# A change to a kernel

A Trainium2 kernel in raw Bass. Each change is traced through the code before it is run; then its result is given, and at the end why.

## The inputs

From the reference program:

~~~python
kernel_name = 'mk_vit_tower_postln_d1_tok_img1024_r4_ba3360'
~~~

The reference program's inputs, by name, type and shape:

~~~text
x: float32 [32, 3, 96, 96]
L0_tok_W: float32 [256, 768]
L0_tok_b: float32 [256]
L0_attn_bv_q: float32 [16, 16]
L0_attn_bv_k: float32 [16, 16]
L0_attn_bv_v: float32 [16, 16]
L0_ffn_gate_w: float32 [8, 256]
L0_ffn_gate_b: float32 [8]
L0_ffn_w1: float32 [8, 256, 352]
L0_ffn_b1: float32 [8, 352]
L0_ffn_w3: float32 [8, 256, 352]
L0_ffn_b3: float32 [8, 352]
L0_ffn_w2: float32 [8, 352, 256]
L0_ffn_b2: float32 [8, 256]
L0_ffn_sw1: float32 [256, 352]
L0_ffn_sb1: float32 [352]
L0_ffn_sw3: float32 [256, 352]
L0_ffn_sb3: float32 [352]
L0_ffn_sw2: float32 [352, 256]
L0_ffn_sb2: float32 [256]
~~~

## The kernel

This version passes the check below. Parts that the changes do not touch are left out, as marked.

~~~python
from contextlib import ExitStack
import concourse.bass as bass
from concourse import mybir
F32 = mybir.dt.float32
BF16 = mybir.dt.bfloat16
I32 = mybir.dt.int32
ALU = mybir.AluOpType
ACT = mybir.ActivationFunctionType
AX = mybir.AxisListType
P = 128
EPS = 1e-5
MASKED = -1e30
def vit_layer(nc, patches_T, tok_wT, tok_b, bq, bk, bv_row, gate_wT, gate_b,
              w1, b1, w3, b3, w2, b2, sw1, sb1, sw3, sb3, sw2, sb2, out):
    K_IN, TOK = patches_T.shape
    D = tok_wT.shape[1]
    IMG = 36
    KC = K_IN // P
    C = D // P
    NH, HD = 16, 16
    HPC = P // HD
    GROUPS = P // 32
    BH = 4
    E, _, HID = w1.shape
    SH = E
    NE = E + 1
    TT = 3 * IMG
    NA = -(-TOK // TT)
    LAST = TOK - (NA - 1) * TT
    CH = 3 * TT
    CHUNKS = [(s, min(CH, TOK - s)) for s in range(0, TOK, CH)]
    NT = TOK // P
    TOP = 2
    R = (TOP * TOK - E) // P + E
    H2 = 2 * HID
    HC = [(s, min(P, HID - s)) for s in range(0, HID, P)]
    NHC = len(HC)
    h1_dram = nc.dram_tensor("h1_rows", (TOK, D), F32).ap()
    y_dram = nc.dram_tensor("y_rows", (R * P, D), F32).ap()
    with ExitStack() as ctx:
        def sb(name, shape, dt=F32):
            return ctx.enter_context(nc.sbuf_tensor(name, shape, dt))
        def sem(name):
            return ctx.enter_context(nc.semaphore(name))
        ident = sb("ident", [P, P])
# ... lines 46 to 49 left out
        before = sb("before", [P, P], BF16)
        ones_bf = sb("ones_bf", [P, P], BF16)
# ... lines 52 to 59 left out
        tri_i = sb("tri_i", [P, E, E])
        half_neg = sb("half_neg", [P, 1])
        eps = sb("eps", [P, 1])
# ... lines 63 to 71 left out
        gwT = sb("gwT", [P, C, E])
        gb = sb("gb", [P, E])
        w13 = sb("w13", [P, C, NE * H2])
        w2s = sb("w2s", [P, NHC, NE * D])
        hT_acc = sb("hT_acc", [P, C * TOK])
        hT = hT_acc[:, :].rearrange("p (c t) -> p c t", c=C)
        acc = hT_acc[:, :].rearrange("p (t d) -> p t d", t=NT)
        htok = sb("htok", [P, NA, D])
        resid = htok
        h1T = sb("h1T", [P, C, TOK])
        gath = sb("gath", [P, KC * TOK])
# ... lines 83 to 105 stand in the diff
            return gath[:, route_at[0] - n:route_at[0]]
        lg = sb("lg", [P, NT, E])
        lmax = sb("lmax", [P, NT])
        lex = sb("lex", [P, NT, E])
        lsum = sb("lsum", [P, NT])
        lrec = sb("lrec", [P, NT])
        probs = sb("probs", [P, NT, E])
        biased = sb("biased", [P, NT, E])
        pair_a = route_f(NT * E * E).rearrange("p (t e j) -> p t e j", t=NT, e=E)
# ... lines 115 to 122 stand in the diff
        cmp_n = sb("cmp_n", [P, E, NT])
        ntile = sb("ntile", [P, E])
        cmp_c = sb("cmp_c", [P, E, E])
        tstart = sb("tstart", [P, E])
        tend = sb("tend", [P, E])
        place = sb("place", [P, NT, E])
        slot_f = sb("slot_f", [P, TOP, NT])
        slot = sb("slot", [P, TOP * NT], I32)
# ... lines 131 to 144 left out
        up1 = sb("up1", [P, HID])
        up3 = sb("up3", [P, HID])
        gated = sb("gated", [P, 2, HID])
        hid = sb("hid", [P, 2, HID])
        hidT = sb("hidT", [P, 2, NHC, P])
        yb = sb("yb", [P, 2, D])
        ps_lo = ctx.enter_context(nc.psum_tensor("ps_lo", [P, 4, 512], F32))
        ps_hi = ctx.enter_context(nc.psum_tensor("ps_hi", [P, 4, 512], F32))
        wT_loaded = sem("wT_loaded")
        small_loaded = sem("small_loaded")
# ... lines 155 to 160 stand in the diff
        consts_ready = sem("consts_ready")
        dve_chain = sem("dve_chain")
        embed_done = sem("embed_done")
        hT_ready = sem("hT_ready")
        q_ready = sem("q_ready")
        scores_done = sem("scores_done")
        sig_done = sem("sig_done")
        tr_done = sem("tr_done")
        v_ready = sem("v_ready")
# ... lines 170 to 173 left out
        mv_ready = sem("mv_ready")
        vareps_ready = sem("vareps_ready")
        rstd_ready = sem("rstd_ready")
        h1_ready = sem("h1_ready")
        h1_stored = sem("h1_stored")
        h1tr_done = sem("h1tr_done")
        h1T_ready = sem("h1T_ready")
        logits_done = sem("logits_done")
        shifted_ready = sem("shifted_ready")
        exp_done = sem("exp_done")
        sel_ready = sem("sel_ready")
        prefix_done = sem("prefix_done")
# ... lines 186 to 189 left out
        xg_loaded = [sem(f"xg_loaded{i}") for i in range(2)]
        xtr_done = sem("xtr_done")
        xT_ready = sem("xT_ready")
        mm1_done = sem("mm1_done")
        up1_ready = sem("up1_ready")
        up3_ready = sem("up3_ready")
        gated_ready = sem("gated_ready")
        hid_ready = sem("hid_ready")
        htr_done = sem("htr_done")
        hidT_ready = sem("hidT_ready")
        mm2_done = sem("mm2_done")
# ... lines 201 to 207 stand in the diff
        mv2_ready = sem("mv2_ready")
# ... lines 209 to 218 stand in the diff
        def shared_tile(n):
            return n if n < SF else n - R
        def small_inputs():
            return [(bias_d[:, :], tok_b), (qk[:, 0, :], bq), (qk[:, 1, :], bk),
                    (vrow[:, :], bv_row.partition_broadcast(P)),
                    (gwT[:, :, :], gate_wT.rearrange("(c p) e -> p c e", p=P)),
                    (gb[:, :], gate_b.partition_broadcast(P))]
        block = ctx.enter_context(nc.Block())
        @block.sync
        def _(sp):
            sp.dma_start(wT[:, :, :], tok_wT.rearrange("(k p) d -> p k d", p=P)).then_inc(wT_loaded, 16)
            for n, (s, m) in enumerate(CHUNKS):
                sp.dma_start(patch[:, :, s:s + m],
                             patches_T[:, s:s + m].rearrange("(k p) t -> p k t", p=P)).then_inc(patch_loaded[n], 16)
# ... lines 233 to 238 stand in the diff
                                 w.rearrange("(c p) n -> p c n", p=P)).then_inc(weights_loaded, 16)
                full_rows = (HID // P) * P
                sp.dma_start(w2s[:, 0:HID // P, e * D:(e + 1) * D],
                             d[0:full_rows, :].rearrange("(c p) n -> p c n", p=P)).then_inc(weights_loaded, 16)
                sp.dma_start(w2s[0:HID - full_rows, NHC - 1, e * D:(e + 1) * D],
                             d[full_rows:HID, :]).then_inc(weights_loaded, 16)
            with sp.Fori(0, NA - 1) as t:
                sp.wait_ge(h1_ready, t + 1)
                sp.dma_start(h1_dram[bass.ds(t * TT, TT), :], htok[0:TT, bass.ds(t, 1), :]).then_inc(h1_stored, 16)
# ... lines 248 to 265 stand in the diff
            with sp.Fori(0, R - 2, 2) as r:
# ... lines 267 to 278 stand in the diff
            def link(ins):
                chain[0] += 1
                ins.then_inc(pool_chain, 1)
                pool.wait_ge(pool_chain, chain[0])
            nc.gpsimd.memset(half_neg[:, :], -0.5)
            nc.gpsimd.memset(eps[:, :], EPS)
# ... lines 285 to 299 left out
                                         compare_op=ALU.is_ge, fill=MASKED, base=0,
                                         pattern=[[-IMG, TT // IMG], [0, IMG]], channel_multiplier=1))
            nc.gpsimd.tensor_copy(ident_bf[:, :], ident[:, :])
# ... lines 303 to 320 stand in the diff
                if r >= 2:
                    pool.wait_ge(xg_loaded[r % 2], 16 * (r // 2))
                    pool.wait_ge(xtr_done, r - 1)
                nc.gpsimd.indirect_dma_start(
                    out=xg[:, r % 2, :], out_offset=None, in_=h1_dram,
                    in_offset=bass.IndirectOffsetOnAxis(ap=idx[:, r:r + 1], axis=0),
# ... lines 327 to 346 stand in the diff
            for n, (s, m) in enumerate(CHUNKS):
                for c in range(C):
                    act.wait_ge(embed_done, C * n + c + 1)
                    nc.scalar.activation(hT[:, c, s:s + m], ps_hi[:, (n % 2) * C + c, 0:m], ACT.Identity,
                                         bias=bias_d[:, c:c + 1]).then_inc(hT_ready, 1)
            def sigmoid(t, u, rows):
                act.wait_ge(scores_done, t + 1)
                if not isinstance(t, int) or t >= 2:
                    act.wait_ge(av_done, t - 1)
                nc.scalar.activation(
                    att[u][0:rows, :, 0:BH * rows], ps_lo[0:rows, :, 0:BH * rows],
                    ACT.Sigmoid).then_inc(sig_done, 1)
            def keep_h1T(t, rows):
                act.wait_ge(h1tr_done, t + 1)
                nc.scalar.activation(h1T[:, :, bass.ds(t * TT, rows)],
                                     ps_hi[:, 3, 0:C * rows].rearrange("p (c t) -> p c t", c=C),
                                     ACT.Copy).then_inc(h1T_ready, 1)
# ... lines 364 to 378 left out
            act.wait_ge(shifted_ready, 1)
            nc.scalar.activation(lex[:, :, :], lg[:, :, :], ACT.Exp).then_inc(exp_done, 1)
            def keep_xT(n, u):
                r = n - SF
                act.wait_ge(xtr_done, r + 1)
                act.wait_ge(mm1_done, n - 1)
                nc.scalar.activation(xT[:, u, :], ps_hi[:, 0, 0:C * P], ACT.Copy).then_inc(xT_ready, 1)
# ... lines 386 to 390 left out
            def keep_hidT(n, u):
                act.wait_ge(htr_done, n + 1)
                if not isinstance(n, int) or n >= 2:
                    act.wait_ge(mm2_done, n - 1)
                nc.scalar.activation(hidT[:, u, 0:NHC - 1, :], ps_hi[:, 1, 0:(NHC - 1) * P], ACT.Copy)
                rows = HC[-1][1]
# ... lines 397 to 408 stand in the diff
                step(n, 0)
                step(n + 1, 1)
            for n in range(LOOP1, NS + 1):
                step(n, n % 2)
        @block.vector
        def _(dve):
            chain = [0]
            def link(ins):
                chain[0] += 1
                ins.then_inc(dve_chain, 1)
                dve.wait_ge(dve_chain, chain[0])
            v = nc.vector
            dve.wait_ge(consts_ready, 1)
# ... lines 422 to 434 left out
            for c in range(C):
                last = v.tensor_scalar(sel_qk[:, c, :], own_head[:, :], sgn_qk[:, c:c + 1], None, ALU.mult)
            link(last)
            def queries(t, u, rows):
                if not isinstance(t, int) or t >= 2:
                    dve.wait_ge(scores_done, t - 1)
                for c in range(C):
                    last = v.tensor_tensor(qx[u][:, c, :, 0:rows],
                                           hT[:, bass.ds(c, 1), bass.ds(t * TT, rows)].broadcast_to([P, HPC, rows]),
                                           sel_qk[:, c, :].unsqueeze(2).broadcast_to([P, HPC, rows]), ALU.mult)
                last.then_inc(q_ready, 1)
            def values(t, u, rows):
# ... lines 447 to 450 left out
                for j in range(2):
                    last = v.tensor_tensor(heads[:, :, 48 * j:48 * j + HD],
# ... lines 453 to 455 left out
                last.then_inc(v_ready, 1)
            def residual(t, u, rows):
# ... lines 458 to 460 left out
                v.tensor_tensor(zT[:, u, 0:C * rows].rearrange("p (c t) -> p c t", c=C),
                                ps_hi[:, 0, 0:C * rows].rearrange("p (c t) -> p c t", c=C),
                                hT[:, :, bass.ds(t * TT, rows)], ALU.add).then_inc(zT_ready, 1)
            def moments(t, u, rows):
                dve.wait_ge(ztr_done, t + 1)
                v.bn_stats(stats[0:rows, u, :], ps_hi[0:rows, 1, 0:D]).then_inc(stats_ready, 1)
                dve.wait_ge(consts_ready, 1)
                dve.wait_ge(stats_ready, t + 1)
                v.bn_aggr(mv[0:rows, u, :], stats[0:rows, u, :]).then_inc(mv_ready, 1)
            def normalise(t, u, rows):
                dve.wait_ge(rstd_ready, t + 1)
                v.tensor_scalar(htok[0:rows, bass.ds(t, 1), :], ps_hi[0:rows, 1, 0:D],
                                mv[0:rows, u, 0:1], rstd[0:rows, u, :], ALU.subtract,
                                ALU.mult).then_inc(h1_ready, 1)
# ... lines 475 to 486 left out
            dve.wait_ge(hT_ready, C * len(CHUNKS))
# ... lines 488 to 491 left out
            with dve.Fori(1, NA - 5, 2) as t:
                tile(t, 1, TT, TT)
                tile(t + 1, 0, TT, TT)
            tile(NA - 4, 1, TT, TT)
            tile(NA - 3, 0, TT, TT, LAST)
            tile(NA - 2, 1, TT, LAST, 0)
# ... lines 498 to 545 stand in the diff
                    dve.wait_ge(hid_ready, n - 1)
                v.tensor_tensor(gated[:, u, :], up1[:, :], up3[:, :], ALU.mult).then_inc(gated_ready, 1)
            def keep_y(n, u):
                dve.wait_ge(mm2_done, n + 1)
                if routed(n):
                    r = n - SF
                    e = dve.value_load(eid[0:1, bass.ds(r, 1)], min_val=0, max_val=E - 1)
                    if not isinstance(n, int) or r >= 2:
                        dve.wait_ge(y_stored[u], r // 2 * 16 if isinstance(n, int) else (r - u) * 8)
                    v.tensor_tensor(yb[:, u, :], ps_hi[:, 3, 0:D], b2b[:, bass.ds(e * D, D)],
# ... lines 556 to 561 stand in the diff
                    if n == 0:
                        dve.wait_ge(resid_loaded, 16)
                    v.tensor_tensor(acc[:, t, :], acc[:, t, :], resid[:, t, :], ALU.add).then_inc(acc_ready, 1)
            def step(n, u):
                if not isinstance(n, int) or n < NS:
                    gate(n, u)
                if not isinstance(n, int) or n >= 2:
                    keep_y(n - 2, u)
            def find_slots():
                dve.wait_ge(prefix_done, 1)
# ... lines 572 to 584 left out
                link(v.tensor_scalar(tstart[:, :], tstart[:, :], float(P), None, ALU.mult))
                link(v.tensor_tensor(place[:, :, :], ps_hi[:, 2, 0:NT * E].rearrange("p (t e) -> p t e", e=E),
                                     tstart[:, :].unsqueeze(1).broadcast_to([P, NT, E]), ALU.add))
                link(v.tensor_tensor(tmp[:, :, :, :], hot[:, :, :, :],
                                     place[:, :, :].unsqueeze(1).broadcast_to([P, TOP, NT, E]), ALU.mult))
                link(v.tensor_reduce(slot_f[:, :, :], tmp[:, :, :, :], AX.X, ALU.add))
                link(v.tensor_copy(slot[:, :], slot_f[:, :, :].rearrange("p k t -> p (k t)")))
                v.tensor_scalar(slot_hi[:, :], slot[:, :], 7, None, ALU.arith_shift_right)
# ... lines 593 to 598 stand in the diff
                link(v.tensor_tensor(in_tile[:, :, :], iota_f[:, 0:R].unsqueeze(1).broadcast_to([P, n, R]),
                                     hi_f[:, :].unsqueeze(2).broadcast_to([P, n, R]), ALU.is_equal))
                v.tensor_scalar(ids[:, :, 0:R], in_tile[:, :, :], part_f[:, :], None, ALU.mult)
                for k in range(TOP):
                    last = v.tensor_tensor(ids[:, k * NT:(k + 1) * NT, R:2 * R], in_tile[:, k * NT:(k + 1) * NT, :],
                                           iota_f[:, 0:NT].unsqueeze(2).broadcast_to([P, NT, R]), ALU.mult)
                last.then_inc(onehot_ready, 1)
            def find_tokens():
                dve.wait_ge(index_done, 1)
                link(v.tensor_copy(idx_f[:, :], ps_hi[:, 2, 0:2 * R]))
# ... lines 609 to 652 stand in the diff
            pe.wait_ge(wT_loaded, 16)
            for n, (s, m) in enumerate(CHUNKS):
                pe.wait_ge(patch_loaded[n], 16)
                if n >= 2:
                    pe.wait_ge(hT_ready, C * (n - 1))
                for c in range(C):
                    for k in range(KC):
                        last = mm(ps_hi[:, (n % 2) * C + c, 0:m], wT[:, k, c * P:(c + 1) * P], patch[:, k, s:s + m],
                                  start=(k == 0), stop=(k == KC - 1))
                    last.then_inc(embed_done, 1)
            def scores(t, rows):
                if not isinstance(t, int) or t >= 1:
                    pe.wait_ge(sig_done, t)
                pe.wait_ge(q_ready, t + 1)
                for b in range(NH // BH):
                    c, h = b * BH // HPC, b * BH % HPC
                    bank = ps_lo[0:rows, b, 0:BH * rows].rearrange("p (h q) -> p h q", h=BH)
                    mm(bank, ident_bf[0:rows, 0:rows],
                       mask_bf[0:rows, 0:rows].unsqueeze(1).broadcast_to([rows, BH, rows]), start=True, stop=False)
                    last = mm(bank, hT[:, c, t * TT:t * TT + rows], qx[t % 2][:, c, h:h + BH, 0:rows],
                              start=False, stop=True)
                last.then_inc(scores_done, 1)
            def to_tokens(t, rows):
                if t >= 1:
                    pe.wait_ge(v_ready, t)
                for c in range(C):
                    last = nc.tensor.transpose(ps_hi[0:rows, 2, c * P:(c + 1) * P], hT[:, c, bass.ds(t * TT, rows)],
                                               ident[:, :])
                last.then_inc(tr_done, 1)
            def attend(t, u, rows):
                pe.wait_ge(sig_done, t + 1)
                pe.wait_ge(v_ready, t + 1)
                if t >= 1:
                    pe.wait_ge(zT_ready, t)
                for c in range(C):
                    for j in range(2):
                        for g in range(GROUPS):
                            h = (c * GROUPS + g) * 2 + j
                            x = h % BH * rows
                            last = mm(ps_hi[32 * g:32 * g + 32, 0, c * rows:(c + 1) * rows],
                                      vt[u][0:rows, h * 32:(h + 1) * 32], att[u][0:rows, h // BH, x:x + rows],
                                      start=(j == 0), stop=(j == 1))
                last.then_inc(av_done, 1)
            def z_transpose(t, u, rows):
                pe.wait_ge(zT_ready, t + 1)
                if t >= 1:
                    pe.wait_ge(h1_ready, t)
                for c in range(C):
                    last = nc.tensor.transpose(ps_hi[0:rows, 1, c * P:(c + 1) * P],
                                               zT[:, u, c * rows:(c + 1) * rows], ident[:, :])
                last.then_inc(ztr_done, 1)
            def h1_transpose(t, rows):
                pe.wait_ge(h1_ready, t + 1)
                if not isinstance(t, int) or t >= 1:
                    pe.wait_ge(h1T_ready, t)
                for c in range(C):
# ... lines 709 to 737 stand in the diff
                if not isinstance(n, int) or r >= 1:
                    pe.wait_ge(xT_ready, r)
                for c in range(C):
                    last = nc.tensor.transpose(ps_hi[:, 0, c * P:(c + 1) * P],
                                               xg[:, u, c * P:(c + 1) * P], ident[:, :])
                last.then_inc(xtr_done, 1)
            def expert_of(n):
                if routed(n):
                    return pe.value_load(eid[0:1, bass.ds(n - SF, 1)], min_val=0, max_val=E - 1)
                return SH
            def up(n, u):
                e = expert_of(n)
                if routed(n):
                    pe.wait_ge(xT_ready, n - SF + 1)
                if not isinstance(n, int) or n >= 2:
                    pe.wait_ge(gated_ready, n - 1)
                for i in range(2):
                    for c in range(C):
                        if routed(n):
                            x = xT[:, u, c * P:(c + 1) * P]
                        else:
                            x = h1T[:, c, shared_tile(n) * P:(shared_tile(n) + 1) * P]
                        last = mm(ps_lo[:, u * 2 + i, 0:HID], x, w13[:, c, bass.ds(e * H2 + i * HID, HID)],
                                  start=(c == 0), stop=(c == C - 1))
                last.then_inc(mm1_done, 1)
            def hid_transpose(n, u):
                pe.wait_ge(hid_ready, n + 1)
                if not isinstance(n, int) or n >= 1:
                    pe.wait_ge(hidT_ready, n)
                for j, (s, m) in enumerate(HC):
                    last = nc.tensor.transpose(ps_hi[0:m, 1, j * P:(j + 1) * P], hid[:, u, s:s + m], ident[:, :])
                last.then_inc(htr_done, 1)
            def down(n, u):
                e = expert_of(n)
                pe.wait_ge(hidT_ready, n + 1)
                if not isinstance(n, int) or n >= 1:
                    pe.wait_ge(y_ready, n)
                for j, (s, m) in enumerate(HC):
                    last = mm(ps_hi[:, 3, 0:D], hidT[0:m, u, j, :], w2s[0:m, j, bass.ds(e * D, D)],
# ... lines 777 to 811 stand in the diff
            for n in range(LOOP1, NS + 2):
                step(n, n % 2)
_IN = ["patches_T", "tok_wT", "tok_b", "bq", "bk", "bv_row", "gate_wT", "gate_b", "w1", "b1", "w3", "b3",
       "w2", "b2", "sw1", "sb1", "sw3", "sb3", "sw2", "sb2"]
def kernel(**inputs):
# ... lines 817 to 820 left out
    B, C, H, W = a["x"].shape
    PS = 16
    h, w = H // PS, W // PS
    D = a["tok_W"].shape[0]
# ... lines 825 to 844 left out
~~~

## The check

Each version is built for the chip and then run in the instruction-level simulator with its race detector on. The run must end, and the outputs must be finite and agree with the reference within bounds. A version can fail by a data race, a semaphore race, a deadlock, NaN or inf, wrong values, a read of memory that it has not written, or a refusal by the build. The simulator fills memory that was never written with NaN and refuses most reads of bytes that still belong to an earlier tile.

## Change 1, to the kernel above

~~~diff
--- before.py
+++ after.py
@@ -83,23 +83,27 @@
         patch = gath[:, :].rearrange("p (k t) -> p k t", k=KC)
         xg = gath[:, 0:2 * D].rearrange("p (u d) -> p u d", u=2)
         yg = gath[:, 0:TOP * NT * D].rearrange("p (t k d) -> p t k d", t=NT, k=TOP)
-        fin = gath[:, TOP * NT * D:(TOP * NT + 3) * D].rearrange("p (u d) -> p u d", u=3)
         QN = C * HPC * TT
         AN = NH * TT
         VN = NH * 32
-        BIAS_N = NE * (H2 + D)
-        scratch = sb("scratch", [P, max(2 * (QN + AN + VN), BIAS_N)])
+        BN = max(2 * (QN + AN + VN), E * H2 + NE * D)
+        scratch = sb("scratch", [P, BN])
+        sb13 = sb("sb13", [P, H2])
         qx = [scratch[:, i * QN:(i + 1) * QN].rearrange("p (c h t) -> p c h t", c=C, h=HPC) for i in range(2)]
         att = [scratch[:, 2 * QN + i * AN:2 * QN + (i + 1) * AN].rearrange("p (b x) -> p b x", b=NH // BH)
                for i in range(2)]
         vt = [scratch[:, 2 * (QN + AN) + i * VN:2 * (QN + AN) + (i + 1) * VN] for i in range(2)]
-        b13 = scratch[:, 0:NE * H2]
-        b2b = scratch[:, NE * H2:BIAS_N]
+        b13 = scratch[:, 0:E * H2]
+        b2b = scratch[:, E * H2:E * H2 + NE * D]
         zT = sb("zT", [P, 2, C * TT])
         stats = sb("stats", [P, 2, 6])
         mv = sb("mv", [P, 2, 2])
         var_eps = sb("var_eps", [P, 2, 1])
         rstd = sb("rstd", [P, 2, 1])
+        stats2 = sb("stats2", [P, NT, 6])
+        mv2 = sb("mv2", [P, NT, 2])
+        var_eps2 = sb("var_eps2", [P, NT])
+        rstd2 = sb("rstd2", [P, NT])
         route_at = [0]
         def route_f(n):
             route_at[0] += n
@@ -115,8 +119,7 @@
         pair_b = route_f(NT * E * E).rearrange("p (t e j) -> p t e j", t=NT, e=E)
         rank = sb("rank", [P, NT, E])
         hot = sb("hot", [P, TOP, NT, E])
-        sel = sb("sel", [P, NT, E], BF16)
-        selcum = sb("selcum", [P, NT + 1, E], BF16)
+        sel = sb("sel", [P, NT + 1, E], BF16)
         rw = sb("rw", [P, TOP, NT])
         tmp = sb("tmp", [P, TOP, NT, E])
         full = sb("full", [P, NT])
@@ -155,6 +158,7 @@
         patch_loaded = [sem(f"patch_loaded{n}") for n in range(len(CHUNKS))]
         weights_loaded = sem("weights_loaded")
         sbias_loaded = sem("sbias_loaded")
+        sb2_loaded = sem("sb2_loaded")
         rbias_loaded = sem("rbias_loaded")
         resid_loaded = sem("resid_loaded")
         pool_chain = sem("pool_chain")
@@ -201,7 +205,7 @@
         y_ready = sem("y_ready")
         acc_ready = sem("acc_ready")
         y_stored = [sem(f"y_stored{i}") for i in range(2)]
-        yg_loaded = [sem(f"yg_loaded{i}") for i in range(3)]
+        yg_loaded = [sem(f"yg_loaded{i}") for i in range(NT)]
         mix0_ready = sem("mix0_ready")
         mix_ready = sem("mix_ready")
         stats2_ready = sem("stats2_ready")
@@ -209,10 +213,11 @@
         vareps2_ready = sem("vareps2_ready")
         rstd2_ready = sem("rstd2_ready")
         final_ready = sem("final_ready")
-        out_stored = [sem(f"out_stored{i}") for i in range(3)]
-        SF = 4
+        out_stored = sem("out_stored")
+        SF = 5
         RL = SF + R
         NS = NT + R
+        BATCHES = [(0, NT - 3), (NT - 3, NT)]
         LOOP0, LOOP1 = SF + 4, SF + 4 + (RL - 1 - SF - 4) // 2 * 2
         def routed(n):
             return not isinstance(n, int) or SF <= n < RL
@@ -233,6 +238,8 @@
                 if n == 0:
                     for dst, src in small_inputs():
                         sp.dma_start(dst, src).then_inc(small_loaded, 16)
+            for i, b in enumerate((sb1, sb3)):
+                sp.dma_start(sb13[:, i * HID:(i + 1) * HID], b.partition_broadcast(P)).then_inc(sbias_loaded, 16)
             for e, (a, c, d) in [(SH, (sw1, sw3, sw2))] + [(e, (w1[e], w3[e], w2[e])) for e in range(E)]:
                 for i, w in enumerate((a, c)):
                     sp.dma_start(w13[:, :, e * H2 + i * HID:e * H2 + (i + 1) * HID],
@@ -248,18 +255,15 @@
             sp.wait_ge(h1_ready, NA)
             sp.dma_start(h1_dram[(NA - 1) * TT:TOK, :], htok[0:LAST, NA - 1, :]).then_inc(h1_stored, 16)
             sp.wait_ge(av_done, NA)
-            for i, b in enumerate((sb1, sb3)):
-                sp.dma_start(b13[:, SH * H2 + i * HID:SH * H2 + (i + 1) * HID],
-                             b.partition_broadcast(P)).then_inc(sbias_loaded, 16)
-            sp.dma_start(b2b[:, SH * D:(SH + 1) * D], sb2.partition_broadcast(P)).then_inc(sbias_loaded, 16)
+            sp.dma_start(b2b[:, SH * D:(SH + 1) * D], sb2.partition_broadcast(P)).then_inc(sb2_loaded, 16)
+            sp.wait_ge(h1_stored, 16 * NA)
+            sp.wait_ge(h1tr_done, NA)
+            sp.dma_start(resid[:, 0:NT, :], h1_dram.rearrange("(t p) d -> p t d", p=P)).then_inc(resid_loaded, 16)
             for i, b in enumerate((b1, b3)):
                 sp.dma_start(b13[:, 0:E * H2].rearrange("p (e x) -> p e x", e=E)[:, :, i * HID:(i + 1) * HID],
                              b.partition_broadcast(P)).then_inc(rbias_loaded, 16)
             sp.dma_start(b2b[:, 0:E * D].rearrange("p (e x) -> p e x", e=E),
                          b2.partition_broadcast(P)).then_inc(rbias_loaded, 16)
-            sp.wait_ge(h1_stored, 16 * NA)
-            sp.wait_ge(h1tr_done, NA)
-            sp.dma_start(resid[:, 0:NT, :], h1_dram.rearrange("(t p) d -> p t d", p=P)).then_inc(resid_loaded, 16)
             def store_y(r, u):
                 sp.wait_ge(y_ready, r + SF + 1)
                 sp.dma_start(y_dram[bass.ds(r * P, P), :], yb[:, u, :]).then_inc(y_stored[u], 16)
@@ -267,12 +271,10 @@
                 store_y(r, 0)
                 store_y(r + 1, 1)
             store_y(R - 1, 0)
-            with sp.Fori(0, NT - 2, 3) as t:
-                for u in range(3):
-                    sp.wait_ge(final_ready, t + u + 1)
-                    sp.dma_start(out[bass.ds((t + u) * P, P), :], fin[:, u, :]).then_inc(out_stored[u], 16)
-            for u in range(3):
-                sp.wait_ge(out_stored[u], 16 * (NT // 3))
+            with sp.Fori(0, NT) as t:
+                sp.wait_ge(final_ready, t + 1)
+                sp.dma_start(out[bass.ds(t * P, P), :], acc[:, bass.ds(t, 1), :]).then_inc(out_stored, 16)
+            sp.wait_ge(out_stored, 16 * NT)
         @block.gpsimd
         def _(pool):
             chain = [0]
@@ -303,18 +305,18 @@
             nc.gpsimd.tensor_copy(ones_bf[:, :], ones_f[:, :])
             nc.gpsimd.tensor_copy(iota_f[:, :], iota_row[:, :])
             link(nc.gpsimd.tensor_copy(part_f[:, :], part[:, :]))
-            nc.gpsimd.memset(selcum[:, 0, :], 0.0).then_inc(consts_ready, 1)
-            def inverse_deviation(t, u, rows, mvs, vareps, done):
-                pool.wait_ge(mvs, t + 1)
+            nc.gpsimd.memset(sel[:, NT, :], 0.0).then_inc(consts_ready, 1)
+            def inverse_deviation(t, u, rows):
+                pool.wait_ge(mv_ready, t + 1)
                 nc.gpsimd.tensor_tensor(var_eps[0:rows, u, :], mv[0:rows, u, 1:2], eps[0:rows, :],
-                                        ALU.add).then_inc(vareps, 1)
-                pool.wait_ge(vareps, t + 1)
+                                        ALU.add).then_inc(vareps_ready, 1)
+                pool.wait_ge(vareps_ready, t + 1)
                 nc.gpsimd.tensor_tensor(rstd[0:rows, u, :], var_eps[0:rows, u, :], half_neg[0:rows, :],
-                                        ALU.pow).then_inc(done, 1)
+                                        ALU.pow).then_inc(rstd_ready, 1)
             with pool.Fori(0, NA - 2, 2) as t:
-                inverse_deviation(t, 0, TT, mv_ready, vareps_ready, rstd_ready)
-                inverse_deviation(t + 1, 1, TT, mv_ready, vareps_ready, rstd_ready)
-            inverse_deviation(NA - 1, 0, LAST, mv_ready, vareps_ready, rstd_ready)
+                inverse_deviation(t, 0, TT)
+                inverse_deviation(t + 1, 1, TT)
+            inverse_deviation(NA - 1, 0, LAST)
             pool.wait_ge(idx_ready, 1)
             pool.wait_ge(h1_stored, 16 * NA)
             for r in range(R):
@@ -327,20 +329,19 @@
                 ).then_inc(xg_loaded[r % 2], 16)
             pool.wait_ge(y_stored[0], 16 * ((R + 1) // 2))
             pool.wait_ge(y_stored[1], 16 * (R // 2))
-            def final_tile(t):
-                inverse_deviation(t, t % 2, P, mv2_ready, vareps2_ready, rstd2_ready)
             for t in range(NT):
-                if t >= 3:
-                    pool.wait_ge(yg_loaded[t % 3], 16 * TOP * (t // 3))
                 for k in range(TOP):
                     nc.gpsimd.indirect_dma_start(
                         out=yg[:, t, k, :], out_offset=None, in_=y_dram,
                         in_offset=bass.IndirectOffsetOnAxis(ap=slot[:, k * NT + t:k * NT + t + 1], axis=0),
-                    ).then_inc(yg_loaded[t % 3], 16)
-                if t >= 3:
-                    final_tile(t - 3)
-            for t in range(NT - 3, NT):
-                final_tile(t)
+                    ).then_inc(yg_loaded[t], 16)
+            for i, (a, b) in enumerate(BATCHES):
+                pool.wait_ge(mv2_ready, b)
+                nc.gpsimd.tensor_tensor(var_eps2[:, a:b], mv2[:, a:b, 1], eps[:, :].broadcast_to([P, b - a]),
+                                        ALU.add).then_inc(vareps2_ready, 1)
+                pool.wait_ge(vareps2_ready, i + 1)
+                nc.gpsimd.tensor_tensor(rstd2[:, a:b], var_eps2[:, a:b], half_neg[:, :].broadcast_to([P, b - a]),
+                                        ALU.pow).then_inc(rstd2_ready, 1)
         @block.scalar
         def _(act):
             act.wait_ge(small_loaded, 16 * len(small_inputs()))
@@ -397,12 +398,14 @@
                 nc.scalar.activation(hidT[0:rows, u, NHC - 1, :], ps_hi[0:rows, 1, (NHC - 1) * P:NHC * P],
                                      ACT.Copy).then_inc(hidT_ready, 1)
             def step(n, u):
-                if not isinstance(n, int) or SF <= n + 1 < RL:
+                if not isinstance(n, int) or SF < n + 1 < RL:
                     keep_xT(n + 1, 1 - u)
                 if not isinstance(n, int) or 1 <= n <= NS:
                     keep_hidT(n - 1, 1 - u)
                 if not isinstance(n, int) or n < NS:
                     silu(n, u)
+                if isinstance(n, int) and n == SF - 1:
+                    keep_xT(SF, SF % 2)
             for n in range(LOOP0):
                 step(n, n % 2)
             with act.Fori(LOOP0, LOOP1 - 1, 2) as n:
@@ -498,48 +501,45 @@
             tile(NA - 1, 0, LAST, 0, 0)
             moments(NA - 1, 0, LAST)
             normalise(NA - 1, 0, LAST)
-            dve.wait_ge(logits_done, 1)
-            link(v.tensor_copy(lg[:, :, :], ps_hi[:, 2, 0:NT * E]))
-            link(v.tensor_reduce(lmax[:, :], lg[:, :, :], AX.X, ALU.max))
-            v.tensor_tensor(lg[:, :, :], lg[:, :, :], lmax[:, :].unsqueeze(2).broadcast_to([P, NT, E]),
-                            ALU.subtract).then_inc(shifted_ready, 1)
-            dve.wait_ge(exp_done, 1)
-            link(v.tensor_reduce(lsum[:, :], lex[:, :, :], AX.X, ALU.add))
-            link(v.reciprocal(lrec[:, :], lsum[:, :]))
-            link(v.tensor_tensor(probs[:, :, :], lex[:, :, :], lrec[:, :].unsqueeze(2).broadcast_to([P, NT, E]),
-                                 ALU.mult))
-            link(v.tensor_tensor(biased[:, :, :], probs[:, :, :], gb[:, :].unsqueeze(1).broadcast_to([P, NT, E]),
-                                 ALU.add))
-            other = biased[:, :, :].unsqueeze(2).broadcast_to([P, NT, E, E])
-            own = biased[:, :, :].unsqueeze(3).broadcast_to([P, NT, E, E])
-            v.tensor_tensor(pair_a[:, :, :, :], other, own, ALU.is_gt)
-            link(v.tensor_tensor(pair_b[:, :, :, :], other, own, ALU.is_equal))
-            link(v.tensor_tensor(pair_b[:, :, :, :], pair_b[:, :, :, :],
-                                 tri_i[:, :, :].unsqueeze(1).broadcast_to([P, NT, E, E]), ALU.mult))
-            link(v.tensor_tensor(pair_a[:, :, :, :], pair_a[:, :, :, :], pair_b[:, :, :, :], ALU.add))
-            link(v.tensor_reduce(rank[:, :, :], pair_a[:, :, :, :], AX.X, ALU.add))
-            for k in range(TOP):
-                v.tensor_scalar(hot[:, k, :, :], rank[:, :, :], float(k), None, ALU.is_equal)
-            link(v.tensor_scalar(sel[:, :, :], rank[:, :, :], float(TOP), None, ALU.is_lt))
-            for t in range(NT):
-                link(v.tensor_tensor(selcum[:, t + 1, :], selcum[:, t, :], sel[:, t, :], ALU.add))
-            v.tensor_tensor(tmp[:, :, :, :], hot[:, :, :, :],
-                            probs[:, :, :].unsqueeze(1).broadcast_to([P, TOP, NT, E]),
-                            ALU.mult).then_inc(sel_ready, 1)
-            dve.wait_ge(sel_ready, 1)
-            link(v.tensor_reduce(rw[:, :, :], tmp[:, :, :, :], AX.X, ALU.add))
+            def softmax():
+                dve.wait_ge(logits_done, 1)
+                lgp = ps_hi[:, 2, D:D + NT * E].rearrange("p (t e) -> p t e", e=E)
+                link(v.tensor_reduce(lmax[:, :], lgp, AX.X, ALU.max))
+                v.tensor_tensor(lg[:, :, :], lgp, lmax[:, :].unsqueeze(2).broadcast_to([P, NT, E]),
+                                ALU.subtract).then_inc(shifted_ready, 1)
+                dve.wait_ge(exp_done, 1)
+                link(v.tensor_reduce(lsum[:, :], lex[:, :, :], AX.X, ALU.add))
+                link(v.reciprocal(lrec[:, :], lsum[:, :]))
+                link(v.tensor_tensor(probs[:, :, :], lex[:, :, :], lrec[:, :].unsqueeze(2).broadcast_to([P, NT, E]),
+                                     ALU.mult))
+                link(v.tensor_tensor(biased[:, :, :], probs[:, :, :], gb[:, :].unsqueeze(1).broadcast_to([P, NT, E]),
+                                     ALU.add))
+            def compare():
+                other = biased[:, :, :].unsqueeze(2).broadcast_to([P, NT, E, E])
+                own = biased[:, :, :].unsqueeze(3).broadcast_to([P, NT, E, E])
+                v.tensor_tensor(pair_a[:, :, :, :], other, own, ALU.is_gt)
+                link(v.tensor_tensor(pair_b[:, :, :, :], other, own, ALU.is_equal))
+            def select():
+                link(v.tensor_tensor(pair_b[:, :, :, :], pair_b[:, :, :, :],
+                                     tri_i[:, :, :].unsqueeze(1).broadcast_to([P, NT, E, E]), ALU.mult))
+                link(v.tensor_tensor(pair_a[:, :, :, :], pair_a[:, :, :, :], pair_b[:, :, :, :], ALU.add))
+                link(v.tensor_reduce(rank[:, :, :], pair_a[:, :, :, :], AX.X, ALU.add))
+                v.tensor_scalar(sel[:, 0:NT, :], rank[:, :, :], float(TOP), None, ALU.is_lt).then_inc(sel_ready, 1)
+                for k in range(TOP):
+                    last = v.tensor_scalar(hot[:, k, :, :], rank[:, :, :], float(k), None, ALU.is_equal)
+                link(last)
+                link(v.tensor_tensor(tmp[:, :, :, :], hot[:, :, :, :],
+                                     probs[:, :, :].unsqueeze(1).broadcast_to([P, TOP, NT, E]), ALU.mult))
+                link(v.tensor_reduce(rw[:, :, :], tmp[:, :, :, :], AX.X, ALU.add))
             def gate(n, u):
                 if routed(n):
                     e = dve.value_load(eid[0:1, bass.ds(n - SF, 1)], min_val=0, max_val=E - 1)
-                else:
-                    e = SH
                 dve.wait_ge(mm1_done, n + 1)
                 if not isinstance(n, int) or n >= 1:
                     dve.wait_ge(gated_ready, n)
-                v.tensor_tensor(up1[:, :], ps_lo[:, u * 2, 0:HID], b13[:, bass.ds(e * H2, HID)],
-                                ALU.add).then_inc(up1_ready, 1)
-                v.tensor_tensor(up3[:, :], ps_lo[:, u * 2 + 1, 0:HID], b13[:, bass.ds(e * H2 + HID, HID)],
-                                ALU.add).then_inc(up3_ready, 1)
+                for i, (dst, done) in enumerate(((up1, up1_ready), (up3, up3_ready))):
+                    bias = b13[:, bass.ds(e * H2 + i * HID, HID)] if routed(n) else sb13[:, i * HID:(i + 1) * HID]
+                    v.tensor_tensor(dst[:, :], ps_lo[:, u * 2 + i, 0:HID], bias, ALU.add).then_inc(done, 1)
                 dve.wait_ge(up1_ready, n + 1)
                 dve.wait_ge(up3_ready, n + 1)
                 if not isinstance(n, int) or n >= 2:
@@ -556,6 +556,8 @@
                                     ALU.add).then_inc(y_ready, 1)
                 else:
                     t = shared_tile(n)
+                    if n == 0:
+                        dve.wait_ge(sb2_loaded, 16)
                     v.tensor_tensor(acc[:, t, :], ps_hi[:, 3, 0:D], b2b[:, SH * D:(SH + 1) * D],
                                     ALU.add).then_inc(y_ready, 1)
                     dve.wait_ge(y_ready, n + 1)
@@ -593,6 +595,7 @@
                 link(v.tensor_scalar(slot_lo[:, :], slot[:, :], P - 1, None, ALU.bitwise_and))
                 v.tensor_copy(hi_f[:, :], slot_hi[:, :])
                 link(v.tensor_copy(lo_f[:, :], slot_lo[:, :]))
+            def one_hots():
                 n = TOP * NT
                 v.tensor_tensor(at_pos[:, :, :], iota_f[:, :].unsqueeze(1).broadcast_to([P, n, P]),
                                 lo_f[:, :].unsqueeze(2).broadcast_to([P, n, P]), ALU.is_equal)
@@ -609,44 +612,46 @@
                 link(v.scalar_tensor_tensor(out=idx_f[:, 0:R], in0=idx_f[:, R:2 * R], scalar=float(P),
                                             in1=idx_f[:, 0:R], op0=ALU.mult, op1=ALU.add))
                 v.tensor_copy(idx[:, :], idx_f[:, 0:R]).then_inc(idx_ready, 1)
-            dve.wait_ge(sbias_loaded, 16 * 3)
+            between = {0: (softmax, compare), 1: (select,), 2: (find_slots,), 3: (one_hots, find_tokens)}
+            dve.wait_ge(sbias_loaded, 16 * 2)
             for n in range(LOOP0):
                 if n == SF:
                     dve.wait_ge(eid_ready, 1)
                     dve.wait_ge(rbias_loaded, 16 * 3)
                 step(n, n % 2)
-                if n == 0:
-                    find_slots()
-                if n == 1:
-                    find_tokens()
+                for part_of_routing in between.get(n, ()):
+                    part_of_routing()
             with dve.Fori(LOOP0, LOOP1 - 1, 2) as n:
                 step(n, 0)
                 step(n + 1, 1)
+            def combine(t):
+                dve.wait_ge(yg_loaded[t], 16 * TOP)
+                dve.wait_ge(acc_ready, t + 1)
+                for k, done in enumerate((mix0_ready, mix_ready)):
+                    v.scalar_tensor_tensor(out=acc[:, t, :], in0=yg[:, t, k, :], scalar=rw[:, k, t:t + 1],
+                                           in1=acc[:, t, :], op0=ALU.mult, op1=ALU.add).then_inc(done, 1)
+                    dve.wait_ge(done, t + 1)
+                v.bn_stats(stats2[:, t, :], acc[:, t, :]).then_inc(stats2_ready, 1)
+                dve.wait_ge(stats2_ready, t + 1)
+                v.bn_aggr(mv2[:, t, :], stats2[:, t, :]).then_inc(mv2_ready, 1)
+            def finish(i):
+                dve.wait_ge(rstd2_ready, i + 1)
+                for t in range(*BATCHES[i]):
+                    v.tensor_scalar(acc[:, t, :], acc[:, t, :], mv2[:, t, 0:1], rstd2[:, t:t + 1],
+                                    ALU.subtract, ALU.mult).then_inc(final_ready, 1)
+            combined = 0
             for n in range(LOOP1, NS + 2):
                 step(n, n % 2)
-            def combine(t, u, first):
-                dve.wait_ge(yg_loaded[u], (t - u) // 3 * 32 + 32 if isinstance(t, int) else (t - u + 3) * 32 // 3)
-                v.scalar_tensor_tensor(out=acc[:, t, :], in0=yg[:, t, 0, :], scalar=rw[:, 0, t:t + 1],
-                                       in1=acc[:, t, :], op0=ALU.mult, op1=ALU.add).then_inc(mix0_ready, 1)
-                dve.wait_ge(mix0_ready, t + 1)
-                v.scalar_tensor_tensor(out=acc[:, t, :], in0=yg[:, t, 1, :], scalar=rw[:, 1, t:t + 1],
-                                       in1=acc[:, t, :], op0=ALU.mult, op1=ALU.add).then_inc(mix_ready, 1)
-                dve.wait_ge(mix_ready, t + 1)
-                v.bn_stats(stats[:, t % 2, :], acc[:, t, :]).then_inc(stats2_ready, 1)
-                dve.wait_ge(stats2_ready, t + 1)
-                v.bn_aggr(mv[:, t % 2, :], stats[:, t % 2, :]).then_inc(mv2_ready, 1)
-            def finish(t):
-                dve.wait_ge(rstd2_ready, t + 1)
-                if t >= 3:
-                    dve.wait_ge(out_stored[t % 3], 16 * (t // 3))
-                v.tensor_scalar(fin[:, t % 3, :], acc[:, t, :], mv[:, t % 2, 0:1], rstd[:, t % 2, :],
-                                ALU.subtract, ALU.mult).then_inc(final_ready, 1)
-            dve.wait_ge(acc_ready, NT)
-            for t in range(NT):
-                combine(t, t % 3, t)
-                if t >= 1:
-                    finish(t - 1)
-            finish(NT - 1)
+                while combined < min(NT - 3, 2 * (n - RL - 3)):
+                    combine(combined)
+                    combined += 1
+            for t in range(combined, NT - 3):
+                combine(t)
+            for t in range(NT - 3, NT):
+                combine(t)
+                if t == NT - 3:
+                    finish(0)
+            finish(1)
         @block.tensor
         def _(pe):
             mm = nc.tensor.matmul
@@ -709,29 +714,15 @@
                     last = nc.tensor.transpose(ps_hi[:, 3, c * rows:(c + 1) * rows],
                                                htok[0:rows, bass.ds(t, 1), c * P:(c + 1) * P], ident[0:rows, 0:rows])
                 last.then_inc(h1tr_done, 1)
-            pe.wait_ge(consts_ready, 1)
-            pe.wait_ge(hT_ready, C * len(CHUNKS))
-            rows = [TT] * (NA - 1) + [LAST]
-            scores(0, TT)
-            to_tokens(0, TT)
-            for t in range(NA):
-                if t + 1 < NA:
-                    to_tokens(t + 1, rows[t + 1])
-                    scores(t + 1, rows[t + 1])
-                if t >= 1:
-                    z_transpose(t - 1, (t - 1) % 2, TT)
-                attend(t, t % 2, rows[t])
-                if t >= 2:
-                    h1_transpose(t - 2, TT)
-            z_transpose(NA - 1, (NA - 1) % 2, LAST)
-            h1_transpose(NA - 2, TT)
-            h1_transpose(NA - 1, LAST)
-            pe.wait_ge(h1T_ready, NA)
-            for t in range(NT):
-                for c in range(C):
-                    last = mm(ps_hi[:, 2, t * E:(t + 1) * E], h1T[:, c, t * P:(t + 1) * P], gwT[:, c, :],
-                              start=(c == 0), stop=(c == C - 1))
-            last.then_inc(logits_done, 1)
+            def logits(t):
+                pe.wait_ge(h1T_ready, t + 1)
+                lo, hi = t * TT // P, (TOK if t == NA - 1 else (t + 1) * TT) // P
+                for k in range(lo, hi):
+                    for c in range(C):
+                        last = mm(ps_hi[:, 2, D + k * E:D + (k + 1) * E], h1T[:, c, k * P:(k + 1) * P], gwT[:, c, :],
+                                  start=(c == 0), stop=(c == C - 1))
+                if t == NA - 1:
+                    last.then_inc(logits_done, 1)
             def x_transpose(n, u):
                 r = n - SF
                 pe.wait_ge(xg_loaded[u], 16 * (r // 2 + 1) if isinstance(n, int) else (r - u + 2) * 8)
@@ -777,35 +768,64 @@
                               start=(j == 0), stop=(j == NHC - 1))
                 last.then_inc(mm2_done, 1)
             def step(n, u):
-                if not isinstance(n, int) or SF <= n + 1 < RL:
-                    x_transpose(n + 1, 1 - u)
                 if not isinstance(n, int) or n < NS:
                     up(n, u)
+                if not isinstance(n, int) or SF < n + 1 < RL:
+                    x_transpose(n + 1, 1 - u)
                 if not isinstance(n, int) or 1 <= n <= NS:
                     hid_transpose(n - 1, 1 - u)
                 if not isinstance(n, int) or n >= 2:
                     down(n - 2, u)
             def prefix():
                 pe.wait_ge(sel_ready, 1)
-                mm(ps_hi[:, 2, 0:NT * E], before[:, :], sel[:, :, :], start=True, stop=False)
-                mm(ps_hi[:, 2, 0:NT * E], ones_bf[:, :], selcum[:, 0:NT, :], start=False, stop=True)
-                mm(ps_hi[:, 2, NT * E:NT * E + E], ones_bf[:, :], selcum[:, NT, :], start=True,
-                   stop=True).then_inc(prefix_done, 1)
+                mm(ps_hi[:, 2, 0:(NT + 1) * E], before[:, :], sel[:, :, :], start=True, stop=False)
+                for t in range(NT):
+                    last = mm(ps_hi[:, 2, (t + 1) * E:(NT + 1) * E].rearrange("p (t e) -> p t e", e=E), ones_bf[:, :],
+                              sel[:, t, :].unsqueeze(1).broadcast_to([P, NT - t, E]), start=False, stop=(t == NT - 1))
+                last.then_inc(prefix_done, 1)
             def slot_tokens():
                 pe.wait_ge(onehot_ready, 1)
                 for i in range(TOP * NT):
                     last = mm(ps_hi[:, 2, 0:2 * R], at_pos[:, i, :], ids[:, i, :], start=(i == 0),
                               stop=(i == TOP * NT - 1))
                 last.then_inc(index_done, 1)
+            pe.wait_ge(consts_ready, 1)
+            pe.wait_ge(hT_ready, C * len(CHUNKS))
+            rows = [TT] * (NA - 1) + [LAST]
+            scores(0, TT)
+            to_tokens(0, TT)
+            for t in range(NA):
+                if t + 1 < NA:
+                    if t >= 3:
+                        pe.wait_ge(v_ready, t + 1)
+                        logits(t - 3)
+                    to_tokens(t + 1, rows[t + 1])
+                    scores(t + 1, rows[t + 1])
+                if t >= 1:
+                    z_transpose(t - 1, (t - 1) % 2, TT)
+                attend(t, t % 2, rows[t])
+                if t >= 2:
+                    h1_transpose(t - 2, TT)
+            z_transpose(NA - 1, (NA - 1) % 2, LAST)
             pe.wait_ge(weights_loaded, 16 * 4 * NE)
-            for n in range(LOOP0):
-                if n == SF - 1:
+            pe.wait_ge(sig_done, NA)
+            up(0, 0)
+            h1_transpose(NA - 2, TT)
+            h1_transpose(NA - 1, LAST)
+            pe.wait_ge(v_ready, NA)
+            for t in range(NA - 4, NA):
+                logits(t)
+            up(1, 1)
+            hid_transpose(0, 0)
+            for n in range(2, LOOP0):
+                if n == SF:
                     pe.wait_ge(eid_ready, 1)
                 step(n, n % 2)
-                if n == 0:
+                if n == 2:
                     prefix()
-                if n == 1:
+                if n == SF - 1:
                     slot_tokens()
+                    x_transpose(SF, SF % 2)
             with pe.Fori(LOOP0, LOOP1 - 1, 2) as n:
                 step(n, 0)
                 step(n + 1, 1)
~~~

### Trace

1. The hunks, in order.
 - Buffers: `fin` goes, `scratch` is resized, and `sb13`, `stats2`, `mv2`, `var_eps2` and `rstd2` are new. `sel` gains a row and `selcum` goes.
 - Semaphores: `sb2_loaded` is new, `yg_loaded` has NT entries, `out_stored` is single.
 - Constants: `SF` goes 4 to 5, which moves `RL`, `LOOP0` and `LOOP1`. `BATCHES` is new.
 - Sync queue: the shared biases `sb1` and `sb3` load early, the `resid` load precedes the routed biases, and output is stored from `acc`.
 - Pool: memset of `sel[:, NT, :]`, tail gathers without waits, batched final deviation.
 - Act: `keep_xT(SF, SF % 2)` moves to the end of step SF-1.
 - DVE: routing is cut into parts between steps, with new `combine` and `finish`.
 - PE: `logits` goes to bank 2 columns from D and is interleaved with attention, `up(0, 0)` is early, `prefix` is rewritten, `x_transpose(SF, SF % 2)` follows `slot_tokens`.

2. Logits in bank 2. Does `logits(t - 3)` collide with DVE's `values` reading the transposes in bank 2? `pe.wait_ge(v_ready, t + 1)` precedes it, and `to_tokens(t + 1)` has not yet been issued, so no DVE read of the bank is open. The in-loop calls cover 0 to NA-5 and the tail covers NA-4 to NA-1. The ranges `t * TT // P` to `(t + 1) * TT // P` meet end to end: 0-0, 0-1, 1-2, and the last ends at NT. A `start=True` clears bits and not data, as the Trainium skill's PSUM page says, so earlier columns survive. Where Act places `keep_h1T` among its sigmoids is left out, so that cycle cannot be traced.

3. Early `up(0, 0)`. It writes `ps_lo` banks 0 and 1. `pe.wait_ge(sig_done, NA)` closes the sigmoid reads. Its `h1T` tile 0 lies under `h1T_ready`, already waited on by earlier logits. Does the order DVE gate(0), then softmax, lock against Act's Exp, which precedes Act's steps? Gate(0) needs only `mm1_done` 1, and PE goes on to the logits without `hid_ready`. DVE then releases `shifted_ready`, Act runs Exp and later silu(0), and PE's `hid_transpose(0, 0)` follows. No cycle is visible.

4. `prefix`. Block k receives `before` times `sel[k]` plus ones times `sel[0..k-1]`. Block NT receives zero plus all NT rows, the total that `selcum[NT]` gave. The zero row comes from the Pool memset under `consts_ready`, which PE waits on. The output and rhs are both [P, NT-t, E]. `sel_ready` is attached to the write of `sel`, and DVE's reads of the logits in bank 2 come earlier in that chain. Values hold.

5. Shared biases. `sb13` is loaded with two increments and DVE waits for `16 * 2`. `b2b`'s shared part lands after `av_done` NA and is guarded by `sb2_loaded` at n == 0. The routed biases are guarded at n == SF by `16 * 3`. These close. `scratch` does not grow: its second term loses H2 columns while `sb13` gains H2. The total cannot be formed.

6. `SF = 5` and parity. `step(n, n % 2)` hands u = n % 2, while r = n - SF. With SF = 4, u equals r % 2. With SF = 5, n = 5 gives r = 0 and u = 1; n = 6 gives r = 1 and u = 0. Is every user of `xg` on the same convention?
 - Pool, outside the altered lines: `out=xg[:, r % 2, :]` with `.then_inc(xg_loaded[r % 2], 16)`. Gather r = 0 fills slot 0 and r = 1 fills slot 1.
 - PE: `pe.wait_ge(xg_loaded[u], 16 * (r // 2 + 1) ...)` and a read of `xg[:, u, ...]`.
 - `x_transpose(5, 1)` therefore waits on `xg_loaded[1]` >= 16 and transposes gather 1 as if it were tile 0.
 - `x_transpose(6, 0)` waits on `xg_loaded[0]` >= 16 and reads slot 0.

7. Does Pool's guard hold slot 0 for that second read? For r = 2 Pool waits `xg_loaded[0]` >= 16 and `pool.wait_ge(xtr_done, r - 1)`, which is `xtr_done` >= 1. The first increment of `xtr_done` comes from `x_transpose(5, 1)`, the reader of slot 1. So gather 2 starts writing slot 0 as soon as slot 1 has been read. PE meanwhile waits for `xT_ready` 1, runs `up(5, 1)`, and reads slot 0 in `x_transpose(6, 0)`. Its wait of 16 was already met by gather 0, so it does not cover gather 2, whose completion would make the count 32. Pool does not wait for `xtr_done` 2 before gather 2 either. The indirect DMA write and the PE read of `xg[:, 0, :]` have no ordering in either direction. Under SF = 4 the same guard named slot 0's own reader, which is why it was sound.

8. Does something earlier stop the run or order the two? Gathers 0 and 1 carry no reuse waits and need only `idx_ready` and `h1_stored`. DVE posts `idx_ready` in `find_tokens` after step 3. PE's `slot_tokens` is issued after its step 4, whose `up(4)` needs `gated_ready` 3 and whose `down(2)` needs `y_ready` 2. DVE has reached both by step 3. So PE arrives at `x_transpose(5, 1)`, and Act's `keep_xT(5, 1)` at the end of its step 4 matches. The race is reached.

9. Output side. `keep_y(5, 1)` writes `yb[:, 1, :]`, but `store_y(0, 0)` waits `y_ready` >= 6 and reads `yb[:, 0, :]`. Only `keep_y(6, 0)` writes that slot, later, and with r = 1 it has no `y_stored` wait. The store can read unwritten bytes or race with that write. It comes two steps after step 7's conflict.

10. The dynamic loop. LOOP0 = 9 is odd, and `step(n, 0)` gives n = 9 slot 0, whereas static step 8 already transposed and copied tile 9 with u = 1. `up(9, 0)` then reads `xT[:, 0]`, which holds tile 8. This is a further fault and is met later.

11. Tail. `combine` waits `yg_loaded[t]` >= 32 and `acc_ready` t + 1. `BATCHES` splits at NT-3, where `finish(0)` needs mv2 for 0 to NT-4, all issued by then. Each `acc` store waits for its own `final_ready`. This part closes.

12. Weighing. The first fault met is the unordered pair on `xg` slot 0: gather 2 against the PE transpose of n = 6. The missing order is structural and holds on every schedule. Behind it lie the unwritten or racing `yb` slot, then wrong tiles throughout. The forecast is a data race report.

Verdict before the run: it fails with a data race (chance of passing: 3 in 100).

### Result

The version failed with a data race.

~~~text
RaceCondition: Single-core race (core 0)
READ(gath) without proper synchronization with prior op WRITE(gath) that updates xg_loaded0 to 32, but this READ only waited on xg_loaded0 >= 16. The prior op is SDMA packets on SWDGE queue 0 (qPoolDynamic) engines 0,1,2,3,4,5,6,7,8,9,10,11,12,13,14,15 (#2 on engine 0).
Prior Instruction I-250 :  PL DMACopy out=[dt.float32@gath_set:[[6912, 128], [1, 256]]] in=[dt.float32@h1_rows_set:[[256, 1152], [1, 256]], dt.int32@idx_set+2:[[25, 128], [1, 1]], R[Pool_last_index_248]] queue=qPoolDynamic mode=Copy oob_is_err=True cce_op=AluOpType.bypass single_packet=False ant_dge_precooked=False  update:S[xg_loaded0]+=16
Current Instruction I-2184 :  PE Matmult wait:S[xT_ready]>=1 out=[dt.float32@ps_hi_set:[[2048, 128], [1, 128]]] in=[dt.float32@ident_set:[[128, 128], [1, 128]], dt.float32@gath_set:[[6912, 128], [1, 128]]] start_tensor_calc=True stop_tensor_calc=True is_transpose=True tile_size=(128, 128) tile_position=(0, 0) 
~~~

## Trying a fix

Steps 6 and 7 found it: gather r = 2 raises `xg_loaded0` to 32 in I-250, while the PE transpose I-2184, `x_transpose(6, 0)`, waits only for 16. `SF = 5` set it off. Pool, the stores and the loop forms take r parity; the repair gives `u` that parity everywhere, keeping `SF = 5` and mending steps 9 and 10 too.

~~~diff
--- before.py
+++ after.py
@@ -406,12 +406,12 @@
                     silu(n, u)
                 if isinstance(n, int) and n == SF - 1:
-                    keep_xT(SF, SF % 2)
+                    keep_xT(SF, 0)
             for n in range(LOOP0):
-                step(n, n % 2)
+                step(n, (n - SF) % 2)
             with act.Fori(LOOP0, LOOP1 - 1, 2) as n:
                 step(n, 0)
                 step(n + 1, 1)
             for n in range(LOOP1, NS + 1):
-                step(n, n % 2)
+                step(n, (n - SF) % 2)
         @block.vector
         def _(dve):
@@ -619,5 +619,5 @@
                     dve.wait_ge(eid_ready, 1)
                     dve.wait_ge(rbias_loaded, 16 * 3)
-                step(n, n % 2)
+                step(n, (n - SF) % 2)
                 for part_of_routing in between.get(n, ()):
                     part_of_routing()
@@ -642,5 +642,5 @@
             combined = 0
             for n in range(LOOP1, NS + 2):
-                step(n, n % 2)
+                step(n, (n - SF) % 2)
                 while combined < min(NT - 3, 2 * (n - RL - 3)):
                     combine(combined)
@@ -810,5 +810,5 @@
             pe.wait_ge(weights_loaded, 16 * 4 * NE)
             pe.wait_ge(sig_done, NA)
-            up(0, 0)
+            up(0, SF % 2)
             h1_transpose(NA - 2, TT)
             h1_transpose(NA - 1, LAST)
@@ -816,20 +816,20 @@
             for t in range(NA - 4, NA):
                 logits(t)
-            up(1, 1)
-            hid_transpose(0, 0)
+            up(1, 1 - SF % 2)
+            hid_transpose(0, SF % 2)
             for n in range(2, LOOP0):
                 if n == SF:
                     pe.wait_ge(eid_ready, 1)
-                step(n, n % 2)
+                step(n, (n - SF) % 2)
                 if n == 2:
                     prefix()
                 if n == SF - 1:
                     slot_tokens()
-                    x_transpose(SF, SF % 2)
+                    x_transpose(SF, 0)
             with pe.Fori(LOOP0, LOOP1 - 1, 2) as n:
                 step(n, 0)
                 step(n + 1, 1)
             for n in range(LOOP1, NS + 2):
-                step(n, n % 2)
+                step(n, (n - SF) % 2)
 _IN = ["patches_T", "tok_wT", "tok_b", "bq", "bk", "bv_row", "gate_wT", "gate_b", "w1", "b1", "w3", "b3",
        "w2", "b2", "sw1", "sb1", "sw3", "sb3", "sw2", "sb2"]
~~~

Tile r = 0 now uses slot 0 on PE, Act and DVE, as Pool's gathers and `store_y` do. LOOP0 = 9 gives r = 4, so the loop's `step(n, 0)` continues the alternation and `(r - u + 2) * 8` stays exact. No count or space changes. Shared tile 0 moves to slot 1 on all engines. The risks are a left-out line that takes n parity, and a second fault in the routing or tail that the first one hid. Chance of passing: 85 in 100.

The patched version passed the check.

The run bears out that the slots now agree, and the check finds no fault in the patched version; by the code, the faults of steps 9 and 10 did stand behind the first one, and the same patch mends them. The patched version was not run on a chip. The patch cures the fault: each engine's `u` now follows r, so the existing waits name the right slot. It adds no wait and gives up no overlap and no part of the change. The mends for steps 9 and 10 passed together with the rest and are not proven singly.

## Why change 1 failed

The rule is the DMA page's in the Trainium skill: only the awaited full completion count shows that the data has landed. A reader's wait that an earlier gather has already met does not by itself order the read against a later gather into the same slot.

In the kernel before the change, SF = 4 made u equal r % 2, so `xtr_done` 1 came from slot 0's own reader.

On a chip. It would be harmed: nothing orders the write and the read, and by the code tile 0 would use gather 1's rows anyway (not run).

The trace in hindsight. The forecast was right. Steps 6 and 7 decided it.

One slip, in step 9: "Only `keep_y(6, 0)` writes that slot". n = 6 is merely the first: in the dynamic loop, which starts at LOOP0 = 9, `step(n, 0)` calls `keep_y(n - 2, 0)` for odd n - 2 from 7 on, and these write `yb[:, 0, :]` too. The early store by `store_y(0, 0)` at `y_ready` >= 6 still follows.

The faults of steps 9 and 10 were not reached by the failing run, and the patched version has neither: `u` is the parity of r in the static steps, and LOOP0 = 9 starts the loop at r = 4 with slot 0. The result confirms step 8's claim that the transpose is reached. Step 2 left Act's `keep_h1T` order open for left-out lines; the patched version ran to the end with it.

To carry over. When a change shifts the offset between a step index and a tile index by an odd amount, recheck every two-slot buffer whose producer uses one parity and consumer the other, with its semaphores, and the parity at which an unrolled-by-two loop starts.
